# A change to a kernel

A Trainium2 kernel in Tile. Each change is traced through the code before it is run; then its result is given, and at the end why.

## The inputs

From the reference program:

~~~python
kernel_name = 'mk_adaln_d1_jaxref_r8_be4a76'
_drawn_inputs = setup_inputs
def setup_inputs(seed: int=0):
    np.random.seed(seed)
    _w = jnp.asarray
    def _L0_attn_setup():
        import jax, jax.numpy as jnp
        import numpy as np
        def _prefix_scan_causal(x, a):
            def combine(c1, c2):
                a1, x1 = c1
                a2, x2 = c2
                return (a2 * a1, a2 * x1 + x2)
            _, h = jax.lax.associative_scan(combine, (a, x), axis=1)
            return h
        key = jax.random.key(seed)
        ks = jax.random.split(key, 4)
        B, S, D = (8, 512, 128)
        scale = 1.0 / np.sqrt(D)
        x = jax.random.normal(ks[0], (B, S, D), dtype=jnp.float32)
        Wg = jax.random.normal(ks[1], (D, D), dtype=jnp.float32) * scale
        Wv = jax.random.normal(ks[2], (D, D), dtype=jnp.float32) * scale
        Wd = jax.random.normal(ks[3], (D, D), dtype=jnp.float32) * scale
        bg = jnp.zeros((D,), jnp.float32)
        bv = jnp.zeros((D,), jnp.float32)
        bd = jnp.full((D,), 1.0, jnp.float32)
        return {'x': x, 'Wg': Wg, 'bg': bg, 'Wv': Wv, 'bv': bv, 'Wd': Wd, 'bd': bd}
    _L0_attn_in = _L0_attn_setup()
    def _L0_ffn_setup():
        import jax, jax.numpy as jnp
        import numpy as np
        D, H, O, E, TOPK = (128, 512, 128, 8, 2)
        B, L = (2, 256)
        ROUTE_SCALE = 1.0
        key = jax.random.key(seed)
        ks = jax.random.split(key, 7)
        gb = float(np.sqrt(6.0 / (E + D)))
        return {'x': jax.random.normal(ks[0], (B, L, D), dtype=jnp.float32), 'gate_w': jax.random.uniform(ks[1], (E, D), jnp.float32, -gb, gb), 'gate_b': jnp.zeros((E,), jnp.float32), 'w1': jax.random.normal(ks[2], (E, D, H), jnp.float32) * 0.02, 'b1': jnp.zeros((E, H), jnp.float32), 'w2': jax.random.normal(ks[3], (E, H, O), jnp.float32) * 0.02, 'b2': jnp.zeros((E, O), jnp.float32)}
    _L0_ffn_in = _L0_ffn_setup()
    _L0_c = _w((lambda *s: np.random.randn(*s).astype(np.float32) * 0.05)(32, 128))
    _L0_wmod = _w((lambda *s: np.random.randn(*s).astype(np.float32) * 0.05)(128, 6 * 128) * 128 ** (-0.5))
    _d = {'L0_attn_x': _L0_attn_in['x'], 'L0_attn_Wg': _L0_attn_in['Wg'], 'L0_attn_bg': _L0_attn_in['bg'], 'L0_attn_Wv': _L0_attn_in['Wv'], 'L0_attn_bv': _L0_attn_in['bv'], 'L0_attn_Wd': _L0_attn_in['Wd'], 'L0_attn_bd': _L0_attn_in['bd'], 'L0_ffn_gate_w': _L0_ffn_in['gate_w'], 'L0_ffn_gate_b': _L0_ffn_in['gate_b'], 'L0_ffn_w1': _L0_ffn_in['w1'], 'L0_ffn_b1': _L0_ffn_in['b1'], 'L0_ffn_w2': _L0_ffn_in['w2'], 'L0_ffn_b2': _L0_ffn_in['b2'], 'L0_c': _L0_c, 'L0_wmod': _L0_wmod}
    _x0 = _d['L0_attn_x']
    _d['L0_attn_x'] = jax.random.normal(jax.random.fold_in(jax.random.key(seed), 1), (32, 256, 128), dtype=_x0.dtype)
    del _x0
    return _d
def setup_inputs(seed=0):
    import zlib
    import numpy as np
    out = dict(_drawn_inputs(seed))
    spreads = {'L0_attn_bg': (0.0, 0.8),
     'L0_attn_bv': (0.0, 0.632),
     'L0_attn_bd': (1.0, 0.6),
     'L0_ffn_gate_b': (0.0, 0.8),
     'L0_ffn_b1': (0.0, 0.8),
     'L0_ffn_b2': (0.0, 0.612)}
    factors = {'L0_ffn_gate_w': 3.684, 'L0_ffn_w1': 6.886, 'L0_ffn_w2': 5.409}
    for name, (base, spread) in spreads.items():
        noise = np.random.default_rng([zlib.crc32(name.encode()), seed]).standard_normal(out[name].shape)
        drawn = base * np.exp(spread * noise) if base else spread * noise
        out[name] = jnp.asarray(drawn.astype(out[name].dtype))
    for name, factor in factors.items():
        out[name] = (out[name] * factor).astype(out[name].dtype)
    return out
~~~

## The kernel

This version passes the check below.

~~~python
from contextlib import ExitStack
import concourse.bass as bass
import concourse.tile as tile
from concourse import mybir
from concourse.masks import make_identity
from concourse._compat import with_exitstack
F32 = mybir.dt.float32
F16 = mybir.dt.float16
BF16 = mybir.dt.bfloat16
I32 = mybir.dt.int32
AF = mybir.ActivationFunctionType
ALU = mybir.AluOpType
AX = mybir.AxisListType
PSUM = bass.MemoryType.PSUM
DRAM = bass.MemoryType.DRAM
ENG = mybir.EngineType
P = 128
E = 8
HID = 512
NCH = HID // P
NB_S = 32
SEQ = 256
NTOK = NB_S * SEQ
NTILE = NTOK // P
EPS = 1e-5
ROW = 132
TPB = 4
RT = 8
EPOCHS = (48, 16)
LEAD = 4
WHY = "worked out on the chip within these bounds"
@with_exitstack
def adaln_block_kernel(ctx, tc, x, wgT, bg, wvT, bv, wdT, bd, gwT, gateb, w1, b1, w2, b2, cT, wmod, out):
    nc = tc.nc
    def pool(name, bufs, **kw):
        return ctx.enter_context(tc.tile_pool(name=name, bufs=bufs, **kw))
    cpool = pool("cpool", 1)
    sm = pool("sm", 2)
    wk = pool("wk", 2)
    rows_p = pool("rows", 2)
    mo = pool("mo", 3)
    dr = pool("dr", 1, space=DRAM)
    ps1 = pool("ps1", 4, space=PSUM)
    ps_h = pool("ps_h", 2, space=PSUM)
    ps_x = pool("ps_x", 1, space=PSUM)
    ps_y = pool("ps_y", 1, space=PSUM)
    def const(shape, dt, name):
        return cpool.tile(shape, dt, tag=name, name=name)
    xts = {}
    def p1_load(blk):
        xts[blk] = wk.tile([P, TPB, P], F32, tag="xt", name="xt", bufs=4)
        nc.sync.dma_start(
            xts[blk], x[blk * TPB * P : (blk + 1) * TPB * P, :].rearrange("(t p) d -> p t d", p=P)
        )
    p1_load(0)
    cts = const([P, NB_S], F32, "cts")
    nc.scalar.dma_start(cts, cT)
    wms = const([P, 6 * P], F32, "wms")
    nc.scalar.dma_start(wms, wmod)
    p1_load(1)
    wq = {}
    for n, src in (("d", wdT), ("v", wvT), ("g", wgT)):
        wq[n] = const([P, P], F32, f"w{n}")
        nc.scalar.dma_start(wq[n], src)
    bq = {}
    for n, src in (("g", bg), ("v", bv), ("d", bd)):
        bq[n] = const([P, 1], F32, f"b{n}")
        nc.sync.dma_start(bq[n], src)
    gws = const([P, E], F32, "gws")
    nc.sync.dma_start(gws, gwT)
    gbias = const([P, E], F32, "gbias")
    nc.sync.dma_start(gbias, gateb.partition_broadcast(P))
    w2s = const([P, E, NCH, P], F32, "w2s")
    b1s = const([P, E, NCH], F32, "b1s")
    b2s = const([P, E, P], F32, "b2s")
    ident = const([P, P], F32, "ident")
    make_identity(nc, ident)
    trim = const([P, P], BF16, "trim")
    nc.gpsimd.memset(trim, 0.0)
    nc.gpsimd.affine_select(
        out=trim, in_=trim, pattern=[[1, P]], compare_op=ALU.is_gt, fill=-1.0, base=0, channel_multiplier=-1
    )
    ones = const([P, P], BF16, "ones")
    nc.gpsimd.memset(ones, 1.0)
    smask = const([P, E, RT], F32, "smask")
    nc.gpsimd.memset(smask, 1.0)
    nc.gpsimd.memset(smask[:, :, 0:1], 0.0)
    ecol_i = const([P, E], I32, "ecol_i")
    nc.gpsimd.iota(ecol_i, pattern=[[1, E]], base=0, channel_multiplier=0)
    ecol = const([P, E], F32, "ecol")
    nc.gpsimd.tensor_copy(ecol, ecol_i)
    desc = const([P, E], F32, "desc")
    nc.gpsimd.tensor_scalar(desc, ecol, -1.0, float(E), ALU.mult, ALU.add)
    pcol_i = const([P, 1], I32, "pcol_i")
    nc.gpsimd.iota(pcol_i, pattern=[[0, 1]], base=0, channel_multiplier=1)
    pcol = const([P, 1], F32, "pcol")
    nc.gpsimd.tensor_copy(pcol, pcol_i)
    pcol128 = const([P, 1], F32, "pcol128")
    nc.gpsimd.tensor_scalar(pcol128, pcol, float(P), None, ALU.mult)
    sig = const([P, NB_S], F32, "sig")
    nc.scalar.activation(sig, cts, AF.Sigmoid)
    sc = const([P, NB_S], F32, "sc")
    nc.vector.tensor_tensor(sc, cts, sig, ALU.mult)
    pm = ps1.tile([P, 512], F32, tag="ps1", name="pm")
    for j in range(6):
        nc.tensor.matmul(
            pm[:, j * NB_S : (j + 1) * NB_S], wms[:, j * P : (j + 1) * P], sc, start=True, stop=True
        )
    md = const([P, 6, NB_S], F32, "md")
    nc.vector.tensor_copy(md.rearrange("p a b -> p (a b)"), pm[:, : 6 * NB_S])
    sa, ga_r, sb, gb_r = (md[:, i, :] for i in (0, 2, 3, 5))
    ca1 = const([P, NB_S], F32, "ca1")
    nc.vector.tensor_scalar(ca1, md[:, 1, :], 1.0, None, ALU.add)
    bq["nd"] = const([P, 1], F32, "bnd")
    nc.vector.tensor_scalar(bq["nd"], bq["d"], -1.0, None, ALU.mult)
    def clamped(src, name):
        sg = const([P, NB_S], F32, name + "_s")
        nc.vector.tensor_scalar(sg, src, 0.0, 2.0, ALU.is_ge, ALU.mult)
        mag = const([P, NB_S], F32, name + "_m")
        nc.vector.scalar_tensor_tensor(mag, src, -1.0, src, ALU.mult, ALU.max)
        nc.vector.tensor_scalar(mag, mag, 0.25, None, ALU.max)
        o = const([P, NB_S], F32, name)
        nc.vector.scalar_tensor_tensor(o, sg, -1.0, mag, ALU.add, ALU.mult)
        return o
    ga = clamped(ga_r, "ga")
    def pow2(m, name):
        pt = ps1.tile([P, 512], F32, tag="ps1", name="pt")
        nc.tensor.transpose(pt[:1, :P], m, ident)
        o = const([1, 1], F32, name + "_o")
        nc.vector.tensor_reduce(o, pt[:1, :P], AX.X, ALU.max)
        nc.vector.tensor_scalar(o, o, 2.0**-30, 2.0**60, ALU.max, ALU.min)
        ud = const([1, 2], I32, name + "_ud")
        nc.vector.tensor_scalar(ud[:, 1:2], o.bitcast(I32), 0x7F800000, None, ALU.bitwise_and)
        nc.vector.tensor_scalar(ud[:, 0:1], ud[:, 1:2], -1.0, float(268 << 23), ALU.mult, ALU.add)
        nc.vector.tensor_scalar(ud[:, 1:2], ud[:, 1:2], float(-(14 << 23)), None, ALU.add)
        pb = ps1.tile([P, 512], F32, tag="ps1", name="pb")
        one = const([1, P], F32, name + "_1")
        nc.vector.memset(one, 1.0)
        nc.tensor.matmul(pb[:, :2], one, ud.bitcast(F32), start=True, stop=True)
        r = const([P, 2], F32, name + "_r")
        nc.vector.tensor_copy(r, pb[:, :2])
        return r
    cb1 = const([P, NB_S], F32, "cb1")
    nc.vector.tensor_scalar(cb1, md[:, 4, :], 1.0, None, ALU.add)
    xb = const([P, 4], F32, "xb")
    nc.vector.tensor_reduce(xb[:, 0:1], cb1, AX.X, ALU.max, apply_absolute_value=True)
    nc.vector.tensor_reduce(xb[:, 1:2], sb, AX.X, ALU.max, apply_absolute_value=True)
    nc.vector.scalar_tensor_tensor(xb[:, 2:3], xb[:, 0:1], 11.4, xb[:, 1:2], ALU.mult, ALU.add)
    sx = pow2(xb[:, 2:3], "sx")
    cbs = const([P, NB_S], F32, "cbs")
    nc.vector.tensor_scalar(cbs, cb1, sx[:, 0:1], None, ALU.mult)
    sbs = const([P, NB_S], F32, "sbs")
    nc.vector.tensor_scalar(sbs, sb, sx[:, 0:1], None, ALU.mult)
    gwi = const([P, P + E], F32, "gwi")
    nc.vector.tensor_copy(gwi[:, :P], ident)
    nc.vector.tensor_scalar(gwi[:, P:], gws, sx[:, 1:2], None, ALU.mult)
    x1 = const([P, NTILE, P], F32, "x1")
    gates = const([P, NTILE, 2], F32, "gates")
    gbb = const([P, NB_S, P], F32, "gbb")
    w1f = gbb.rearrange("p b d -> p (b d)").rearrange("p (e h) -> p e h", e=E)
    w1h = const([P, E, HID], F16, "w1h")
    w1l = const([P, E, HID], F16, "w1l")
    def experts():
        for e in range(E):
            nc.sync.dma_start(w1f[:, e, :], w1[e])
            yield
        nc.scalar.dma_start(b1s, b1)
        nc.scalar.dma_start(b2s.rearrange("p e d -> p (e d)"), b2.partition_broadcast(P))
        wm = const([P, E + 1], F32, "wm")
        for e in range(E):
            nc.scalar.dma_start(w2s[:, e], w2[:, e])
            nc.vector.tensor_reduce(wm[:, e : e + 1], w1f[:, e, :], AX.X, ALU.max, apply_absolute_value=True)
            yield
        nc.vector.tensor_reduce(wm[:, E:], wm[:, :E], AX.X, ALU.max)
        sw = pow2(wm[:, E:], "sw")
        both = const([P, 2], F32, "both")
        nc.vector.tensor_tensor(both, sx, sw, ALU.mult)
        yield
        nc.vector.tensor_scalar(b1s, b1s, both[:, 0:1], None, ALU.mult)
        for e in range(E):
            nc.scalar.activation(w1h[:, e, :], w1f[:, e, :], AF.Copy, scale=sw[:, 0:1])
            nc.vector.scalar_tensor_tensor(
                w1l[:, e, :], w1f[:, e, :], sw[:, 0:1], w1h[:, e, :], ALU.mult, ALU.subtract
            )
            nc.vector.tensor_scalar(w2s[:, e], w2s[:, e], both[:, 1:2], None, ALU.mult)
            yield
        gbt = clamped(gb_r, "gbt")
        pg = ps1.tile([P, 512], F32, tag="ps1", name="pg")
        nc.tensor.transpose(pg[:NB_S, :P], gbt, ident)
        gbrow = const([NB_S, P], F32, "gbrow")
        nc.vector.tensor_copy(gbrow, pg[:NB_S, :P])
        gb_d = dr.tile([NB_S, P], F32, name="gb_d")
        nc.scalar.dma_start(gb_d, gbrow)
        nc.scalar.dma_start(
            gbb.rearrange("p b d -> p (b d)"), gb_d.rearrange("b d -> (b d)").partition_broadcast(P)
        )
        yield
    def stats(src, tag):
        n = TPB
        st = sm.tile([P, n, 6], F32, tag=tag + "st", name=tag + "st")
        for t in range(n):
            nc.vector.bn_stats(st[:, t, :], src[:, t, :])
        def new(nm, dt=F32):
            return sm.tile([P, n], dt, tag=tag + nm, name=tag + nm)
        mean, v, t, y = new("m"), new("v"), new("t"), new("y")
        yi = new("yi", I32)
        nc.vector.tensor_tensor(t, st[:, :, 1], st[:, :, 4], ALU.subtract)
        nc.vector.scalar_tensor_tensor(t, t, 0.25, t, ALU.mult, ALU.mult)
        nc.vector.scalar_tensor_tensor(v, st[:, :, 2], EPS * P, st[:, :, 5], ALU.add, ALU.add)
        nc.vector.scalar_tensor_tensor(v, v, 1.0 / P, t, ALU.mult, ALU.add)
        nc.vector.tensor_tensor(mean, st[:, :, 1], st[:, :, 4], ALU.add)
        nc.vector.tensor_scalar(mean, mean, 0.5, None, ALU.mult)
        nc.vector.tensor_scalar(yi, v.bitcast(I32), 1, None, ALU.arith_shift_right)
        nc.vector.tensor_scalar(y.bitcast(I32), yi, -1.0, float(0x5F3759DF), ALU.mult, ALU.add)
        for _ in range(3):
            nc.vector.tensor_tensor(t, y, y, ALU.mult)
            nc.vector.scalar_tensor_tensor(t, t, -0.5, v, ALU.mult, ALU.mult)
            nc.vector.scalar_tensor_tensor(y, t, 1.5, y, ALU.add, ALU.mult)
        return mean, y
    def normed(src, mr, tag):
        xn = wk.tile([P, TPB, P], F32, tag=tag, name=tag)
        for t in range(TPB):
            nc.vector.tensor_scalar(
                xn[:, t, :], src[:, t, :], mr[0][:, t : t + 1], mr[1][:, t : t + 1], ALU.subtract, ALU.mult
            )
        return xn
    def to_channels(xn, b0, mul, add, tag):
        pt = ps1.tile([P, 512], F32, tag="ps1", name="pt")
        for t in range(TPB):
            nc.tensor.transpose(pt[:, t * P : (t + 1) * P], xn[:, t, :], ident)
        o = wk.tile([P, TPB * P], F32, tag=tag, name=tag)
        for b in range(2):
            s = slice(b * SEQ, (b + 1) * SEQ)
            nc.scalar.activation(
                o[:, s],
                pt[:, s],
                AF.Identity,
                bias=add[:, b0 + b : b0 + b + 1],
                scale=mul[:, b0 + b : b0 + b + 1],
            )
        return o
    def p1_attn(B):
        b0, xt = B["b0"], xts[B["blk"]]
        mr = stats(xt, "a")
        yield
        xn = normed(xt, mr, "xn")
        yield
        hT = to_channels(xn, b0, ca1, sa, "hT")
        yield
        z = {}
        for n in ("d", "v", "g"):
            z[n] = ps1.tile([P, 512], F32, tag="ps1", name="z" + n)
            nc.tensor.matmul(z[n], wq[n], hT, start=True, stop=True)
        oma = wk.tile([P, 512], F32, tag="oma", name="oma")
        nc.scalar.activation(oma, z["d"], AF.Sigmoid, bias=bq["nd"], scale=-1.0)
        a = B["a"] = wk.tile([P, 512], F32, tag="a", name="a")
        nc.scalar.activation(a, z["d"], AF.Sigmoid, bias=bq["d"])
        vi = B["vi"] = wk.tile([P, 512], F32, tag="vi", name="vi")
        nc.vector.scalar_tensor_tensor(vi, z["v"], bq["v"], oma, ALU.add, ALU.mult)
        g = B["g"] = wk.tile([P, 512], F32, tag="g", name="g")
        nc.scalar.activation(g, z["g"], AF.Sigmoid, bias=bq["g"])
        yield
    def p1_scan(B):
        b0, t0 = B["b0"], B["t0"]
        h = wk.tile([P, 512], F32, tag="h", name="h")
        hg = wk.tile([P, 512], F32, tag="hg", name="hg")
        pb = ps1.tile([P, 512], F32, tag="ps1", name="pb")
        for b in range(2):
            s = slice(b * SEQ, (b + 1) * SEQ)
            nc.vector.tensor_tensor_scan(h[:, s], B["a"][:, s], B["vi"][:, s], 0.0, ALU.mult, ALU.add)
            nc.vector.scalar_tensor_tensor(
                hg[:, s], h[:, s], ga[:, b0 + b : b0 + b + 1], B["g"][:, s], ALU.mult, ALU.mult
            )
            for t in (2 * b, 2 * b + 1):
                nc.tensor.transpose(pb[:, t * P : (t + 1) * P], hg[:, t * P : (t + 1) * P], ident)
        yield
        xo = x1[:, t0 : t0 + TPB, :]
        nc.vector.tensor_tensor(
            xo.rearrange("p t d -> p (t d)"), pb, xts.pop(B["blk"]).rearrange("p t d -> p (t d)"), ALU.add
        )
        yield
        mr = stats(xo, "b")
        yield
        B["xn"] = normed(xo, mr, "xn2")
        yield
    def p1_rows(B, rows, lg):
        r0 = B["r0"]
        h2 = to_channels(B["xn"], B["b0"], cbs, sbs, "h2")
        yield
        for t in range(0, TPB, 2):
            pr = ps1.tile([P, 512], F32, tag="ps1", name="pr")
            prv = pr[:, : 2 * (P + E)].rearrange("p (t f) -> p t f", t=2)
            for u in range(2):
                nc.tensor.matmul(
                    prv[:, u, :], h2[:, (t + u) * P : (t + u + 1) * P], gwi, start=True, stop=True
                )
            nc.vector.tensor_tensor(
                lg[:, r0 + t : r0 + t + 2, :],
                prv[:, :, P:],
                gbias.unsqueeze(1).to_broadcast([P, 2, E]),
                ALU.add,
            )
            nc.scalar.copy(rows[:, r0 + t : r0 + t + 2, 0, :P], prv[:, :, :P])
            nc.vector.tensor_copy(
                rows[:, r0 + t : r0 + t + 2, 1, :P], rows[:, r0 + t : r0 + t + 2, 0, :P]
            )
            yield
    def pick(pr, oh, m, n):
        nc.vector.tensor_reduce(m, pr, AX.X, ALU.max)
        q = sm.tile([P, n, E], F32, tag="pq", name="pq")
        nc.vector.tensor_tensor(q, pr, m.unsqueeze(2).to_broadcast([P, n, E]), ALU.is_equal)
        nc.vector.tensor_tensor(q, q, desc.unsqueeze(1).to_broadcast([P, n, E]), ALU.mult)
        mq = sm.tile([P, n], F32, tag="pmq", name="pmq")
        nc.vector.tensor_reduce(mq, q, AX.X, ALU.max)
        nc.vector.tensor_tensor(oh, q, mq.unsqueeze(2).to_broadcast([P, n, E]), ALU.is_equal)
    def route(G, lg, t0):
        n = RT
        bc = lambda a: a.unsqueeze(2).to_broadcast([P, n, E])
        m = sm.tile([P, n], F32, tag="rm", name="rm")
        nc.vector.tensor_reduce(m, lg, AX.X, ALU.max)
        pr = sm.tile([P, n, E], F32, tag="pr", name="pr")
        nc.vector.tensor_tensor(pr, lg, bc(m), ALU.subtract)
        nc.scalar.activation(pr, pr, AF.Exp)
        s = sm.tile([P, n], F32, tag="rs", name="rs")
        nc.vector.tensor_reduce(s, pr, AX.X, ALU.add)
        nc.vector.reciprocal(s, s)
        nc.vector.tensor_tensor(pr, pr, bc(s), ALU.mult)
        oh = sm.tile([P, 2, n, E], F32, tag="oh", name="oh")
        pick(pr, oh[:, 0], gates[:, t0 : t0 + n, 0], n)
        nc.vector.scalar_tensor_tensor(pr, oh[:, 0], -2.0, pr, ALU.mult, ALU.add)
        pick(pr, oh[:, 1], gates[:, t0 : t0 + n, 1], n)
        ohb = sm.tile([P, E, n], BF16, tag="ohb", name="ohb")
        nc.vector.tensor_tensor(ohb.rearrange("p e t -> p t e"), oh[:, 0], oh[:, 1], ALU.add)
        ohf = ohb.rearrange("p e t -> p (e t)")
        pk = ps1.tile([P, 512], F32, tag="ps1", name="pk")
        nc.tensor.matmul(pk[:, : E * n], ones, ohf, start=True, stop=True)
        nc.tensor.matmul(pk[:, E * n : 2 * E * n], trim, ohf, start=True, stop=True)
        inc = sm.tile([P, E, n], F32, tag="inc", name="inc")
        nc.vector.tensor_tensor_scan(
            inc.rearrange("p e t -> p (e t)"),
            smask.rearrange("p e t -> p (e t)"),
            pk[:, : E * n],
            0.0,
            ALU.mult,
            ALU.add,
        )
        pos = sm.tile([P, E, n], F32, tag="pos", name="pos")
        nc.vector.tensor_tensor(pos, inc, G["base"].unsqueeze(2).to_broadcast([P, E, n]), ALU.add)
        nc.vector.tensor_tensor(
            pos.rearrange("p e t -> p (e t)"),
            pk[:, E * n : 2 * E * n],
            pos.rearrange("p e t -> p (e t)"),
            ALU.add,
        )
        nbase = sm.tile([P, E], F32, tag="base", name="base", bufs=3)
        nc.vector.tensor_tensor(nbase, G["base"], inc[:, :, n - 1], ALU.add)
        G["base"] = nbase
        for c in range(2):
            nc.vector.tensor_tensor(oh[:, c], oh[:, c], pos.rearrange("p e t -> p t e"), ALU.mult)
        idx = rows_p.tile([P, 2, n], I32, tag="idx", name="idx")
        idf = sm.tile([P, 2, n], F32, tag="idf", name="idf")
        nc.vector.tensor_reduce(idf, oh, AX.X, ALU.add)
        nc.vector.tensor_copy(idx, idf)
        return idx
    def no_dep(a, others, why):
        for b in others:
            tc.declare_no_dep(a, b, reason=why)
    def dispatch(G, k, rows, lg):
        idx = route(G, lg, G["t0"] + k * RT)
        for t in range(RT):
            for c in range(2):
                i = nc.gpsimd.indirect_dma_start(
                    out=G["slots"][:, :],
                    out_offset=bass.IndirectOffsetOnAxis(ap=idx[:, c, t : t + 1], axis=0),
                    in_=rows[:, t, c, :],
                    in_offset=None,
                ).ins
                no_dep(i, G["scatters"], "each slot is written once")
                no_dep(i, G["reads"], "the tiles read so far are of earlier slots")
                G["scatters"].append(i)
    def open_epoch(gi):
        tg = EPOCHS[gi]
        cap = tg * P + P
        G = {"t0": sum(EPOCHS[:gi]), "tg": tg, "cap": cap, "scatters": [], "reads": [], "backs": [], "n": 0}
        G["slots"] = dr.tile([E * cap + P, ROW], F32, name=f"slots{gi}")
        G["y"] = dr.tile([2 * tg * P, P], F32, name=f"y{gi}")
        ecap = G["ecap"] = const([P, E], F32, f"ecap{gi}")
        nc.gpsimd.tensor_scalar(ecap, ecol, float(cap), None, ALU.mult)
        ecapj = G["ecapj"] = const([P, E], F32, f"ecapj{gi}")
        nc.gpsimd.tensor_scalar(ecapj, ecap, pcol128, None, ALU.add)
        G["base"] = ecap
        done = G["done"] = sm.tile([P, E], F32, tag="done", name="done")
        nc.gpsimd.memset(done, 0.0)
        zr = G["zr"] = const([P, ROW], F32, f"zr{gi}")
        nc.gpsimd.memset(zr, 0.0)
        nc.gpsimd.iota(zr[:, P:].bitcast(I32), pattern=[[0, ROW - P]], base=2 * tg * P, channel_multiplier=1)
        ids = G["ids"] = const([P, tg, 2], I32, f"ids{gi}")
        nc.gpsimd.iota(ids, pattern=[[2 * P, tg], [1, 2]], base=0, channel_multiplier=2)
        return G
    def list_tiles(G, k):
        last = (k + 1) * RT == G["tg"]
        upto = 2 * G["tg"] + E - 1 if last else max(0, 2 * RT * (k + 1) - (E - 1))
        K = upto - G["n"]
        G["n"] = upto
        cap = float(G["cap"])
        def new(nm, w=E, dt=F32):
            return sm.tile([P, w], dt, tag="l" + nm, name="l" + nm)
        nt, ni, end, start, ge, sel = new("nt"), new("ni", E, I32), new("end"), new("st"), new("ge"), new("se")
        if last:
            pi = sm.tile([1, E], I32, tag="pi", name="pi")
            nc.vector.tensor_copy(pi, G["base"][0:1, :])
            for e in range(E):
                if e % 4 == 0:
                    _, at = nc.values_load_multi_w_load_instructions(
                        pi[0:1, e : e + 4],
                        engines=[ENG.SP],
                        min_val=0,
                        max_val=E * G["cap"],
                        skip_runtime_bounds_check_because=WHY,
                    )
                i = nc.sync.dma_start(G["slots"][bass.ds(at[e % 4], P), :], G["zr"]).ins
                no_dep(i, G["scatters"], "each slot is written once")
                no_dep(i, G["reads"], "the tiles read so far are of earlier slots")
                G["scatters"].append(i)
            i = nc.sync.dma_start(G["slots"][E * G["cap"] :, :], G["zr"]).ins
            no_dep(i, G["scatters"], "the last slots are no expert's")
            no_dep(i, G["reads"], "the tiles read so far are of earlier slots")
            G["scatters"].append(i)
        nc.vector.scalar_tensor_tensor(nt, G["base"], float(P - 1 if last else 0), G["ecap"], ALU.add, ALU.subtract)
        nc.vector.tensor_copy(ni, nt)
        nc.vector.tensor_scalar(ni, ni, 7, None, ALU.arith_shift_right)
        nc.vector.tensor_copy(nt, ni)
        nc.vector.tensor_tensor(nt, nt, G["done"], ALU.subtract)
        nc.vector.tensor_tensor_scan(end, smask[:, 0, 1:2].to_broadcast([P, E]), nt, 0.0, ALU.mult, ALU.add)
        nc.vector.tensor_tensor(start, end, nt, ALU.subtract)
        nc.vector.tensor_scalar(ge, end, pcol, None, ALU.is_le)
        nc.vector.scalar_tensor_tensor(sel, start, pcol, ge, ALU.is_le, ALU.subtract)
        tl = new("tl", 2)
        nc.vector.tensor_reduce(tl[:, 1:2], ge, AX.X, ALU.add)
        nc.vector.tensor_tensor(end, G["done"], start, ALU.subtract)
        nc.vector.scalar_tensor_tensor(end, end, float(P), G["ecapj"], ALU.mult, ALU.add)
        nc.vector.tensor_tensor(end, end, sel, ALU.mult)
        nc.vector.tensor_reduce(tl[:, 0:1], end, AX.X, ALU.add)
        if last:
            none = new("no", 1)
            nc.vector.tensor_scalar(none, tl[:, 1:2], float(E), None, ALU.is_ge)
            nc.vector.scalar_tensor_tensor(tl[:, 0:1], none, E * cap, tl[:, 0:1], ALU.mult, ALU.add)
        else:
            nc.vector.tensor_scalar(start, start, -1.0, float(K), ALU.mult, ALU.add)
            nc.vector.scalar_tensor_tensor(start, start, 0.0, nt, ALU.max, ALU.min)
            done = sm.tile([P, E], F32, tag="done", name="done")
            nc.vector.tensor_tensor(done, G["done"], start, ALU.add)
            G["done"] = done
        nc.vector.tensor_scalar(tl[:, 1:2], tl[:, 1:2], float(E - 1), None, ALU.min)
        pt = ps1.tile([P, 512], F32, tag="ps1", name="ptl")
        for f in range(2):
            nc.tensor.matmul(pt[:1, f * P : (f + 1) * P], tl[:, f : f + 1], ident, start=True, stop=True)
        trow = rows_p.tile([1, 2 * P], I32, tag="trow", name="trow", bufs=3)
        nc.vector.tensor_copy(trow, pt[:1, : 2 * P])
        n0 = len(G["scatters"])
        for j in range(K):
            tiles.append({"G": G, "j": j, "trow": trow, "seen": n0})
    tiles = []
    at = {"load": 0, "turn": 0, "up": 0, "down": 0}
    regs = {}
    def moe_load(T):
        G, j, trow = T["G"], T["j"], T["trow"]
        if j % 4 == 0:
            kw = dict(min_val=0, skip_runtime_bounds_check_because=WHY)
            _, regs["row"] = nc.values_load_multi_w_load_instructions(
                trow[0:1, j : j + 4], engines=[ENG.SP], max_val=E * G["cap"], **kw
            )
            _, regs["e"] = nc.values_load_multi_w_load_instructions(
                trow[0:1, P + j : P + j + 4], engines=[ENG.PE, ENG.Activation, ENG.DVE], max_val=E - 1, **kw
            )
        T["e"] = regs["e"][j % 4]
        xs = T["xs"] = mo.tile([P, ROW], F32, tag="xs", name="xs", bufs=LEAD + 3)
        i = nc.sync.dma_start(xs, G["slots"][bass.ds(regs["row"][j % 4], P), :]).ins
        no_dep(i, G["scatters"][T["seen"] :], "slots of later tiles")
        G["reads"].append(i)
    def moe_turn(T):
        px = ps_x.tile([P, 512], F32, tag="px", name="px")
        nc.tensor.transpose(px[:, :P], T["xs"][:, :P], ident)
        xh = T["xh"] = mo.tile([P, P], F16, tag="xh", name="xh")
        xl = T["xl"] = mo.tile([P, P], F16, tag="xl", name="xl")
        nc.scalar.copy(xh, px[:, :P])
        nc.vector.tensor_tensor(xl, px[:, :P], xh, ALU.subtract)
    def moe_up(T):
        e = T["e"]
        ph = ps_h.tile([P, 512], F32, tag="ph", name="ph")
        hh = T["hh"] = mo.tile([P, HID], F32, tag="hh", name="hh")
        w1hf = w1h.rearrange("p e h -> p (e h)")
        w1lf = w1l.rearrange("p e h -> p (e h)")
        for c in range(NCH):
            s = slice(c * P, (c + 1) * P)
            ws = bass.ds(e * HID + c * P, P)
            nc.tensor.matmul(ph[:, s], w1hf[:, ws], T["xh"], start=True, stop=False)
            nc.tensor.matmul(ph[:, s], w1hf[:, ws], T["xl"], start=False, stop=False)
            nc.tensor.matmul(ph[:, s], w1lf[:, ws], T["xh"], start=False, stop=True)
        b1f = b1s.rearrange("p e c -> p (e c)")
        for c in range(NCH):
            s = slice(c * P, (c + 1) * P)
            nc.scalar.activation(hh[:, s], ph[:, s], AF.Relu, bias=b1f[:, bass.ds(e * NCH + c, 1)])
    def moe_down(T):
        G, e = T["G"], T["e"]
        py = ps_y.tile([P, 512], F32, tag="py", name="py")
        w2f = w2s.rearrange("p e c d -> p (e c d)")
        for c in range(NCH):
            s = slice(c * P, (c + 1) * P)
            nc.tensor.matmul(
                py[:, :P], T["hh"][:, s], w2f[:, bass.ds(e * HID + c * P, P)], start=c == 0, stop=c == NCH - 1
            )
        yt = mo.tile([P, P], F32, tag="yt", name="yt")
        b2f = b2s.rearrange("p e d -> p (e d)")
        nc.vector.tensor_tensor(yt, py[:, :P], b2f[:, bass.ds(e * P, P)], ALU.add)
        i = nc.gpsimd.indirect_dma_start(
            out=G["y"][:, :],
            out_offset=bass.IndirectOffsetOnAxis(ap=T["xs"][:, P : P + 1].bitcast(I32), axis=0),
            in_=yt,
            in_offset=None,
            bounds_check=2 * G["tg"] * P - 1,
            oob_is_err=False,
        ).ins
        no_dep(i, G["backs"], "each row of y is written once")
        G["backs"].append(i)
    def moe_step(drain=False):
        n = len(tiles)
        if at["down"] >= n:
            return False
        i = at["up"]
        for f, name, k in (
            (moe_load, "load", i + LEAD),
            (moe_turn, "turn", i + 1),
            (moe_up, "up", i),
            (moe_down, "down", i - 1),
        ):
            while at[name] <= min(k, n - 1):
                f(tiles[at[name]])
                at[name] += 1
        if i >= n and drain:
            while at["down"] < n:
                moe_down(tiles[at["down"]])
                at["down"] += 1
        return True
    def combine(G, b):
        t0 = G["t0"] + b * TPB
        yb = mo.tile([P, TPB, 2, P], F32, tag="yb", name="yb", bufs=2)
        nc.sync.dma_start(
            yb.rearrange("p t c d -> p t (c d)"),
            G["y"][b * TPB * 2 * P : (b + 1) * TPB * 2 * P, :].rearrange("(t p c) d -> p t (c d)", p=P, c=2),
        )
        o = mo.tile([P, TPB, P], F32, tag="o", name="o", bufs=2)
        for t in range(TPB):
            nc.scalar.activation(o[:, t, :], yb[:, t, 0, :], AF.Copy, scale=gates[:, t0 + t, 0:1])
            nc.vector.scalar_tensor_tensor(
                o[:, t, :], yb[:, t, 1, :], gates[:, t0 + t, 1:2], o[:, t, :], ALU.mult, ALU.add
            )
        ov = o.rearrange("p (b t) d -> p b t d", b=2)
        nc.vector.tensor_tensor(
            ov,
            ov,
            gbb[:, t0 // 2 : t0 // 2 + 2, :].unsqueeze(2).to_broadcast([P, 2, 2, P]),
            ALU.mult,
        )
        nc.vector.tensor_tensor(o, o, x1[:, t0 : t0 + TPB, :], ALU.add)
        nc.sync.dma_start(out[t0 * P : (t0 + TPB) * P, :].rearrange("(t p) d -> p t d", p=P), o)
    def together(gens):
        gens = list(gens)
        while gens:
            for g in list(gens):
                try:
                    next(g)
                except StopIteration:
                    gens.remove(g)
            yield
    def front():
        n = NTILE // TPB
        bl = [{"blk": i, "t0": TPB * i, "b0": 2 * i, "r0": i * TPB % RT} for i in range(n)]
        gi, G, k = -1, None, 0
        for s in range(n + 2):
            if 2 <= s + 2 < n:
                p1_load(s + 2)
            gens = []
            if s < n:
                gens.append(p1_attn(bl[s]))
            if 0 <= s - 1 < n:
                gens.append(p1_scan(bl[s - 1]))
            if s >= 2:
                B = bl[s - 2]
                if G is None or B["t0"] == G["t0"] + G["tg"]:
                    gi += 1
                    G = open_epoch(gi)
                    epochs.append(G)
                    k = 0
                if B["r0"] == 0:
                    rows = rows_p.tile([P, RT, 2, ROW], F32, tag="rows", name="rows")
                    lg = rows_p.tile([P, RT, E], F32, tag="lg", name="lg")
                    nc.vector.tensor_copy(
                        rows[:, :, :, P:].bitcast(I32),
                        G["ids"][:, k * RT : (k + 1) * RT, :].unsqueeze(3).to_broadcast([P, RT, 2, ROW - P]),
                    )
                gens.append(p1_rows(B, rows, lg))
            yield from together(gens)
            if s >= 2 and (B["r0"] + TPB) % RT == 0:
                dispatch(G, k, rows, lg)
                yield
                list_tiles(G, k)
                k += 1
                yield
    epochs = []
    fr = front()
    ex = experts()
    step = 0
    acc = 0.0
    for _ in fr:
        if step >= 2:
            next(ex, None)
        step += 1
        acc += RATE
        while acc >= 1.0:
            acc -= 1.0
            if not moe_step():
                acc = 0.0
                break
    done_c = {}
    left = [(G, b) for G in epochs for b in range(G["tg"] // TPB)]
    while moe_step(drain=True):
        if left and left[0][0] is not epochs[-1] and at["down"] > sum(2 * G["tg"] + E - 1 for G in epochs[:1]) + 1:
            combine(*left.pop(0))
    for c in left:
        combine(*c)
RATE = 1.6
_INS = ["x", "wgT", "bg", "wvT", "bv", "wdT", "bd", "gwT", "gateb", "w1", "b1", "w2", "b2", "cT", "wmod"]
def kernel(**inputs):
    import numpy as np
    import concourse.bacc as bacc
    from concourse.bass_utils import run_bass_kernel_spmd
    i = {k: np.asarray(v) for k, v in inputs.items()}
    col = lambda a: a.reshape(-1, 1)
    arrays = {
        "x": i["L0_attn_x"].reshape(NTOK, P),
        "wgT": i["L0_attn_Wg"].T,
        "bg": col(i["L0_attn_bg"]),
        "wvT": i["L0_attn_Wv"].T,
        "bv": col(i["L0_attn_bv"]),
        "wdT": i["L0_attn_Wd"].T,
        "bd": col(i["L0_attn_bd"]),
        "gwT": i["L0_ffn_gate_w"].T,
        "gateb": i["L0_ffn_gate_b"],
        "w1": i["L0_ffn_w1"],
        "b1": i["L0_ffn_b1"].reshape(E, NCH, P).transpose(2, 0, 1),
        "w2": i["L0_ffn_w2"].reshape(E, NCH, P, P).transpose(2, 0, 1, 3),
        "b2": i["L0_ffn_b2"].reshape(-1),
        "cT": i["L0_c"].T,
        "wmod": i["L0_wmod"],
    }
    arrays = {k: np.ascontiguousarray(v) for k, v in arrays.items()}
    nc = bacc.Bacc("TRN2", target_bir_lowering=False, num_devices=1)
    args = [
        nc.dram_tensor(f"in_{k}", arrays[k].shape, mybir.dt.from_np(arrays[k].dtype), kind="ExternalInput").ap()
        for k in _INS
    ]
    args.append(nc.dram_tensor("out", (NTOK, P), F32, kind="ExternalOutput").ap())
    with tile.TileContext(nc) as tc:
        adaln_block_kernel(tc, *args)
    r = run_bass_kernel_spmd(nc, [{f"in_{k}": v for k, v in arrays.items()}], core_ids=[0])
    return r.results[0]["out"].reshape(NB_S, SEQ, P)
~~~

## The check

Each version is built for the chip and then run in the instruction-level simulator with its race detector on. The run must end, and the outputs must be finite and agree with the reference within bounds. A version can fail by a data race, a semaphore race, a deadlock, NaN or inf, wrong values, a read of memory that it has not written, or a refusal by the build. The simulator fills memory that was never written with NaN and refuses most reads of bytes that still belong to an earlier tile. Tile gives a tile its slot at its first write; tiles of one tag take their slots in the order in which the code first writes them, while other ready work may be reordered; a deadlock over slots is found when the kernel is built.

## Change 1, to the kernel above

~~~diff
--- before.py
+++ after.py
@@ -28,6 +28,8 @@
 RT = 8
 EPOCHS = (48, 16)
 LEAD = 4
+WPK = HID + NCH
+NWB = 4
 WHY = "worked out on the chip within these bounds"
 @with_exitstack
 def adaln_block_kernel(ctx, tc, x, wgT, bg, wvT, bv, wdT, bd, gwT, gateb, w1, b1, w2, b2, cT, wmod, out):
@@ -71,7 +73,6 @@
     gbias = const([P, E], F32, "gbias")
     nc.sync.dma_start(gbias, gateb.partition_broadcast(P))
     w2s = const([P, E, NCH, P], F32, "w2s")
-    b1s = const([P, E, NCH], F32, "b1s")
     b2s = const([P, E, P], F32, "b2s")
     ident = const([P, P], F32, "ident")
     make_identity(nc, ident)
@@ -158,8 +159,11 @@
     gates = const([P, NTILE, 2], F32, "gates")
     gbb = const([P, NB_S, P], F32, "gbb")
     w1f = gbb.rearrange("p b d -> p (b d)").rearrange("p (e h) -> p e h", e=E)
-    w1h = const([P, E, HID], F16, "w1h")
-    w1l = const([P, E, HID], F16, "w1l")
+    w1p = const([P, E, WPK], F32, "w1p")
+    w1h = w1p[:, :, :HID].bitcast(F16)[:, :, :HID]
+    w1l = w1p[:, :, :HID].bitcast(F16)[:, :, HID:]
+    b1s = w1p[:, :, HID:]
+    wbuf = [const([P, WPK], F32, f"wbuf{i}") for i in range(NWB)]
     def experts():
         for e in range(E):
             nc.sync.dma_start(w1f[:, e, :], w1[e])
@@ -461,7 +465,7 @@
         for j in range(K):
             tiles.append({"G": G, "j": j, "trow": trow, "seen": n0})
     tiles = []
-    at = {"load": 0, "turn": 0, "up": 0, "down": 0}
+    at = {"load": 0, "weights": 0, "turn": 0, "up": 0, "down": 0}
     regs = {}
     def moe_load(T):
         G, j, trow = T["G"], T["j"], T["trow"]
@@ -471,13 +475,16 @@
                 trow[0:1, j : j + 4], engines=[ENG.SP], max_val=E * G["cap"], **kw
             )
             _, regs["e"] = nc.values_load_multi_w_load_instructions(
-                trow[0:1, P + j : P + j + 4], engines=[ENG.PE, ENG.Activation, ENG.DVE], max_val=E - 1, **kw
+                trow[0:1, P + j : P + j + 4], engines=[ENG.SP, ENG.PE, ENG.DVE], max_val=E - 1, **kw
             )
         T["e"] = regs["e"][j % 4]
         xs = T["xs"] = mo.tile([P, ROW], F32, tag="xs", name="xs", bufs=LEAD + 3)
         i = nc.sync.dma_start(xs, G["slots"][bass.ds(regs["row"][j % 4], P), :]).ins
         no_dep(i, G["scatters"][T["seen"] :], "slots of later tiles")
         G["reads"].append(i)
+    def moe_weights(T):
+        wb = T["wb"] = wbuf[at["weights"] % NWB]
+        nc.sync.dma_start(wb.unsqueeze(1), w1p[:, bass.ds(T["e"], 1), :])
     def moe_turn(T):
         px = ps_x.tile([P, 512], F32, tag="px", name="px")
         nc.tensor.transpose(px[:, :P], T["xs"][:, :P], ident)
@@ -486,21 +493,18 @@
         nc.scalar.copy(xh, px[:, :P])
         nc.vector.tensor_tensor(xl, px[:, :P], xh, ALU.subtract)
     def moe_up(T):
-        e = T["e"]
         ph = ps_h.tile([P, 512], F32, tag="ph", name="ph")
         hh = T["hh"] = mo.tile([P, HID], F32, tag="hh", name="hh")
-        w1hf = w1h.rearrange("p e h -> p (e h)")
-        w1lf = w1l.rearrange("p e h -> p (e h)")
+        wh = T["wb"][:, :HID].bitcast(F16)
         for c in range(NCH):
             s = slice(c * P, (c + 1) * P)
-            ws = bass.ds(e * HID + c * P, P)
-            nc.tensor.matmul(ph[:, s], w1hf[:, ws], T["xh"], start=True, stop=False)
-            nc.tensor.matmul(ph[:, s], w1hf[:, ws], T["xl"], start=False, stop=False)
-            nc.tensor.matmul(ph[:, s], w1lf[:, ws], T["xh"], start=False, stop=True)
-        b1f = b1s.rearrange("p e c -> p (e c)")
+            lo = slice(HID + c * P, HID + (c + 1) * P)
+            nc.tensor.matmul(ph[:, s], wh[:, s], T["xh"], start=True, stop=False)
+            nc.tensor.matmul(ph[:, s], wh[:, s], T["xl"], start=False, stop=False)
+            nc.tensor.matmul(ph[:, s], wh[:, lo], T["xh"], start=False, stop=True)
         for c in range(NCH):
             s = slice(c * P, (c + 1) * P)
-            nc.scalar.activation(hh[:, s], ph[:, s], AF.Relu, bias=b1f[:, bass.ds(e * NCH + c, 1)])
+            nc.scalar.activation(hh[:, s], ph[:, s], AF.Relu, bias=T["wb"][:, HID + c : HID + c + 1])
     def moe_down(T):
         G, e = T["G"], T["e"]
         py = ps_y.tile([P, 512], F32, tag="py", name="py")
@@ -530,6 +534,7 @@
         i = at["up"]
         for f, name, k in (
             (moe_load, "load", i + LEAD),
+            (moe_weights, "weights", i + NWB - 1),
             (moe_turn, "turn", i + 1),
             (moe_up, "up", i),
             (moe_down, "down", i - 1),
@@ -615,6 +620,10 @@
     for _ in fr:
         if step >= 2:
             next(ex, None)
+            next(ex, None)
+        if tiles:
+            for _ in ex:
+                pass
         step += 1
         acc += RATE
         while acc >= 1.0:
~~~

### Trace

1. Hunks in order.
- Constants `WPK = HID + NCH` = 516 and `NWB = 4`.
- The `b1s` tile is removed. `w1p` [128, 8, 516] fp32 is new, and `w1h`, `w1l`, `b1s` become views of it. Four const tiles `wbuf0..3` [128, 516] fp32 are added.
- `at` gains `"weights"`.
- The expert register is loaded on SP, PE and DVE, no longer on Activation.
- New `moe_weights`: an SP DMA from `w1p` at a register index into `wbuf`.
- `moe_up` reads weights and bias statically from `T["wb"]`.
- `moe_step` gains the stage at `i + NWB - 1`.
- The main loop advances `ex` twice per step and drains it once `tiles` is non-empty.

2. Layout. One expert's row is 516 × 4 = 2064 bytes. Bytes 0–1023 are `w1h` (512 fp16), bytes 1024–2047 are `w1l`, and bytes 2048–2063 are `b1s` (4 fp32). In `moe_up`, `wh` has 1024 fp16 columns. For c = 0, `s` is 0:128 and `lo` is 512:640. For c = 3, `s` is 384:512 and `lo` is 896:1024. The bias column `HID + c` is 512..515. Each matches the old `e * HID + c * P` and `e * NCH + c`. Expert starts at e × 2064 are multiples of 4, so both dtypes are element-aligned.

3. Is every byte the weights DMA reads written first? `nc.scalar.activation(w1h[:, e, :], ...)` and the `scalar_tensor_tensor` into `w1l[:, e, :]` cover 2048 bytes for e = 0..7. `nc.scalar.dma_start(b1s, b1)` covers the other 16, with fp32 on both sides, so there is no cast and the last dimension is a contiguous run of 4. `tensor_scalar(b1s, b1s, both[:, 0:1], ...)` scales it in place. All 2064 bytes are written, and they stand before the first `moe_weights` in program order, because `if tiles: for _ in ex: pass` runs ahead of `moe_step` in the same trip. The `w1l` write reads `w1h` and writes disjoint bytes of the same tile.

4. Does the faster `experts()` meet anything too early? It has 8 + 8 + 1 + 8 + 1 = 26 yields. At two per step from step 2, it finishes around step 14. Each round of `front` yields five or six times, and the first `list_tiles` comes after s = 3, beyond step 20, so the drain finds nothing left. The inputs `sx`, `gb_r` and `ident` are written in the prologue. The DMA into `gbb` still follows the last reads of `w1f` in the generator, so that write-after-read keeps its order. The `ps1` tiles `pt`, `pb` and `pg` are each written and read out before the next yield. In the worst interleaving they add one short-lived tile beside the `pb` that `p1_scan` holds across a yield, and the reader of that tile depends on no later `ps1` allocation.

5. Buffer rotation. `wbuf[at["weights"] % NWB]` gives tile n the buffer n mod 4. With i = `at["up"]`, the order inside a call is load to i+4, weights to i+3, turn to i+1, up to i.
- First list: k = 0 gives `upto` = 16 − 7 = 9 tiles. Call i = 0 loads tiles 0..4, copies weights for 0..3 into buffers 0..3, and runs up(0) on buffer 0.
- Call i = 1 copies weights for tile 4 into buffer 0, whose reader up(0) was written in the previous call. It then runs up(1) on buffer 1.
- Starved case, n = 9: call i = 8 has weights clamped at tile 8 and runs up(8). After 16 more tiles arrive, i = 9 copies weights for 9..12 into buffers 1, 2, 3, 0, last read by ups 5, 6, 7, 8, all already traced.
- Last trips: 103 + 39 = 142 tiles, and `min(k, n - 1)` stops at tile 141, buffer 1.

Can weights(i+3) overwrite a buffer that is still unread? It shares only with tile i−1, and `at["up"] = i` means up(i−1) is already traced. These are static accesses on one tile with no `no_dep`, so Tile draws the write-after-read against both the matmuls and the activations, and the read-after-write for up(i+3). `moe_down` does not touch `wb`.

6. Registers. `T["e"]` is set in `moe_load`, which runs to i+4, ahead of weights at i+3 and under the same clamp. SP now needs the value for the DMA and is listed. PE needs it for `w2f[:, bass.ds(...)]` and DVE for `b2f[...]`, and both remain. Does Activation still use `e`? Its bias is now `T["wb"][:, HID + c : HID + c + 1]`, which is static, and `moe_turn`'s copy has no index. On SP, call i = 0 holds two groups of row values and two groups of expert values, about 16, plus four `at` values in the last list. The register count of a sequencer is something the Trainium skill does not say.

7. Is the new DMA legal and in bounds? The source is `w1p[:, ds(e, 1), :]`, shape [128, 1, 516], and the destination is `wb.unsqueeze(1)`, the same shape and dtype, SBUF to SBUF. Partitions come from dim 0, and the dynamic offset moves within the row. e is capped by `ALU.min` at `E - 1`, so the last byte is 7 × 2064 + 2064 = 16512, the row's end. The builder's handling of a register offset on an SBUF-side DMA source is not printed. As a plain copy it belongs on SP according to the Trainium skill, "DMA: Bandwidth & Descriptors".

8. Can SP's queue close a cycle? weights(i+3) waits on up(i−1). That needs turn(i−1), the `xs` load of tile i−1 and weights(i−1), all earlier in program order. Its neighbours include the `xs` loads, `p1_load` and the `trow` register loads, whose producers are also earlier. `wbuf` has `bufs=1` with a tag per tile, so no slot is awaited.

9. Space. Removed: 8192 + 8192 + 128 = 16512 bytes. Added: 16512 + 4 × 2064 = 24768. Growth is 8256 bytes per partition. Large tiles:
- const: `x1` 32 KiB, `gbb` 16, `w2s` 16, `w1p` 16.1, `wbuf` 8.1, `b2s` 4, `wms` 3, others about 9, giving about 104.
- `wk`: `xt` 8, plus ten tags at 2 × 2 KiB, giving 48.
- `rows`: 16.5 + 3 + 0.7, about 20.
- `mo`: `xs` 3.6, `xh`/`xl` 1.5, `hh` 6, `yt` 1.5, `yb` 8, `o` 4, about 25.
- `sm`: about 6.

The total is near 203 KiB. The Trainium skill, "SBUF — State Buffer", puts usable space near 208 KiB, so the margin is about 5 KiB. The small items need bytes. Const others: `wq` 1536, `gwi` 544, `ident` 512, `gates` 512, `md` 768, `trim`/`ones`/`smask` 768, `zr` 1056, `ids` 512, `gbrow` 512, two `_1` tiles 1024, thirteen [P, 32] tiles 1664, and about 30 tiny tiles at 32 bytes, 960. That sums to 10368. Const is then 32768 + 16384 + 16384 + 16512 + 8256 + 4096 + 3072 + 10368 = 107840. `wk` is 49152. `rows` is 16896 + 3072 + 512 + 128 = 20608. `mo` is 3696 + 1536 + 6144 + 1536 + 8192 + 4096 = 25200. `sm` is about 6000. The sum is about 208800 against about 212800, leaving roughly 4 KiB.

10. Weighing. No step reached a failure. The riskiest new access is the overwrite of `wbuf` by weights(i+3), closed by `(moe_weights, "weights", i + NWB - 1)` together with `at["up"] = i`. The remaining exposure is a build refusal: space with about 4 KiB to spare, SP registers, or the dynamic SBUF source. A pass is expected.

Verdict before the run: it passes the check (chance of passing: 70 in 100).

### Result

The version passed the check.

## Why change 1 passed

A near version read memory that it had not written, or went out of bounds:

~~~text
RuntimeError: Attempt to read data for sbuf tensor w1p_192 (id: 50) accessed memory that's partially uninitialized
~~~

From that version to this one:

~~~diff
--- before.py
+++ after.py
@@ -621,4 +621,8 @@
         if step >= 2:
             next(ex, None)
+            next(ex, None)
+        if tiles:
+            for _ in ex:
+                pass
         step += 1
         acc += RATE
~~~

The risk was the order of writes to `w1p` against its new reader. Tile draws dependencies from program order, so a read waits only for writes traced before it; the message shows the simulator refusing the rest.

`front` yields five times in each of s = 0..3, then after `dispatch` and after `list_tiles`, so `tiles` first fills at step 21. With one `next(ex, None)` per step from step 2, that is 20 of 26 yields: 17 preparatory ones, then `w1h`/`w1l` for experts 0..2 only. The first `moe_step` copies `w1p[:, bass.ds(T["e"], 1), :]` for tiles 0..3. That copy, or one soon after, is likely the read behind "w1p_192 ... partially uninitialized"; the message does not name the instruction.

The second `next(ex, None)` finishes all 26 yields at step 14. `if tiles: for _ in ex: pass` guarantees the order whatever the count, and finds nothing left here. Each line alone: not run.

The original kernel had the same single `next`. There the weights were read only in `moe_up`, for tile i rather than i+3, and tiles are listed in expert order. Likely each tile's expert was already converted, which depends on the routing of these inputs and which no line of code guarantees.

The trace in hindsight. Steps 3 and 4 decided it: all of `w1p` is written in program order before the first `moe_weights`.

Step 4 says a round yields "five or six times". Rounds yield five, seven when they dispatch, and six only at s = 17. Its conclusion stands, since `tiles` fills at step 21.

Step 10 ranked the `wbuf` overwrite riskiest; the near version failed on `w1p` instead.

Step 6 left the register limit open, step 7 rested on unprinted builder handling, and step 9 estimated `sm`. The result settles space, SP registers and the register-offset SBUF source for the build and simulator. On the chip: not run.

To carry over. When a change moves a register-indexed read earlier in a software pipeline, and the table it reads is filled by a generator advanced a step at a time, count the yields and confirm that every entry's write is traced before the first read.
